# A change to a kernel

A Trainium2 kernel in raw Bass. Each change is traced through the code before it is run; then its result is given, and at the end why.

## The inputs

The reference program's inputs, by name, type and shape:

~~~text
x: float32 [1250, 512]
src: int32 [20000]
dst: int32 [20000]
edge_type_2: int32 [20000]
edge_type_8: int32 [20000]
edge_weight: float32 [20000]
L0_gnn_W: float32 [512, 1024]
L0_gnn_b: float32 [512]
L1_gnn_W: float32 [512, 512]
L1_gnn_a_src: float32 [8, 64]
L1_gnn_a_dst: float32 [8, 64]
L1_gnn_et_emb: float32 [8, 8]
L1_gnn_ln_gamma: float32 [512]
L1_gnn_ln_beta: float32 [512]
L2_gnn_W_self: float32 [512, 512]
L2_gnn_W_neigh: float32 [512, 512]
L2_gnn_bias: float32 [512]
L2_gnn_gamma: float32 [512]
L2_gnn_beta: float32 [512]
L3_gnn_basis1: float32 [30, 512, 512]
L3_gnn_att1: float32 [2, 30]
L3_gnn_gate_w1: float32 [2, 512, 1]
L3_gnn_root1: float32 [512, 512]
L3_gnn_bias1: float32 [512]
L3_gnn_basis2: float32 [30, 512, 512]
L3_gnn_att2: float32 [2, 30]
L3_gnn_gate_w2: float32 [2, 512, 1]
L3_gnn_root2: float32 [512, 512]
L3_gnn_bias2: float32 [512]
~~~

## The kernel

This version passes the check below. Parts that the changes do not touch are left out, as marked.

~~~python
import concourse.bass as bass
from concourse import mybir
from contextlib import ExitStack
import numpy as np
F32, BF16, I32 = mybir.dt.float32, mybir.dt.bfloat16, mybir.dt.int32
F32R, F16 = mybir.dt.float32r, mybir.dt.float16
ALU, ACT, AX = mybir.AluOpType, mybir.ActivationFunctionType, mybir.AxisListType
P = 128
N, E, D = 1250, 20000, 512
NB = -(-N // P)
NP = NB * P
EP, T = 125, 160
GT = 16
LB = 4
HI, LO = NP >> LB, 1 << LB
KO = HI + LO
PAIRS = E // 256 + NB
SLOTS = 2 * PAIRS
REL = 2
BUCKETS = REL * NB
SRC_PAIRS = -(-((E + BUCKETS * (P - 1)) // P + NB) // 16) * 8
# ... lines 22 to 27 stand in the diff
        nc.clear_and_free_semaphores(taken)
        nc.all_engine_barrier(sem_only=True)
    ctx.callback(give_back)
    def sem(what):
        taken.append(nc.alloc_semaphore(name=f"{name}_{what}_{nc.next_id()}"))
        return taken[-1]
    return sem
def chain(eng, sem):
    count = [0]
    def link(ins):
        count[0] += 1
        ins.then_inc(sem, 1)
        eng.wait_ge(sem, count[0])
    return link
def wait(eng, sem, value):
    if isinstance(value, int) and value <= 0:
        return
    eng.wait_ge(sem, value)
def peeled(eng, n, body, first=1, last=0):
    for i in range(first):
        body(i)
    with eng.Fori(first, n - last) as i:
        body(i)
    for i in range(n - last, n):
        body(i)
def is_first(i):
    return isinstance(i, int) and i == 0
def lagged(eng, steps, width, works, last=0):
    most = max(lag for lag, _ in works)
    def step(i):
        for u in range(width):
            for lag, work in works:
                back = -((u - lag) // width)
                if not (isinstance(i, int) and i < back):
                    work(i - back, u - lag + back * width)
    peeled(eng, steps, step, first=1 + most // width, last=last)
    for n in range(most):
        for lag, work in works:
            if n < lag:
                at = steps * width + n - lag
                work(at // width, at % width)
def constants():
    m = np.arange(HI)
    hb = P // LO
    c = {}
    c["ident"] = np.eye(P)
    e = np.arange(P)
    c["earlier"] = (e[None, :] < e[:, None]) * 1.0
# ... lines 76 to 81 stand in the diff
    c["head_of_feature"] = (feature // DH == np.arange(H)[None, None, :]).reshape(P, -1) * 1.0
    def on_his(a):
        return np.concatenate([a, np.zeros((P - HI, a.shape[1]))])
    same = m[:, None] // hb == m[None, :] // hb
    c["same_block"] = on_his(same * 1.0)
    c["lower_in_block"] = on_his((same & (m[:, None] < m[None, :])) * 1.0)
    c["first_of_lower_block"] = on_his(((m[:, None] % hb == 0) & (m[:, None] // hb < m[None, :] // hb)) * 1.0)
    c["block_head"] = on_his(np.tile(((m % hb == 0) & (m > 0))[:, None] * 1.0, (1, P)))
    cols, at = [], {}
    n = 0
    for k, v in c.items():
        at[k] = (n, n + v.shape[1])
        n += v.shape[1]
        cols.append(v)
    return np.concatenate(cols, 1).astype(np.float32), at
CONSTS, CAT = constants()
class Const:
    def __init__(self, tile):
        self.t = tile
# ... lines 101 to 170 stand in the diff
        ki = sb("key_int", [EP, T], I32)
        ti = sb("int_tmp", [EP, T], I32)
        hif = sb("hi_f", [EP, T], F32)
        lof = sb("lo_f", [EP, T], F32)
        onehot = sb("onehot", [EP, T, KO], BF16)
        onehotT = sb("onehotT", [KO, T, EP], BF16)
        cnt = sb("cnt", [HI, LO, T], F32)
        inc = sb("inc", [HI, LO, T], F32)
        pre = sb("prefix_parts", [HI, 2, LO, T], BF16)
        rankin = sb("rank_in_tile", [EP, T], F32)
        rankto = sb("rank_to_tile", [EP, T], F32)
# ... lines 182 to 186 left out
        with ExitStack() as c1:
# ... lines 188 to 193 left out
            transposed, counted, moved = sem("transposed"), sem("counted"), sem("moved")
# ... lines 195 to 223 left out
            def _(pe):
                def turn(g, _):
                    pe.wait_ge(onehots_ready, g * 2 + 2)
                    wait(pe, moved, g * 3)
# ... lines 228 to 239 left out
                def compare(g, _):
                    pe.wait_ge(moved, g * 3 + 2)
# ... lines 242 to 250 left out
            def _(act):
                with act.Fori(0, G) as g:
                    for w in range(2):
                        act.wait_ge(transposed, g * 2 + (w + 1))
                        nc.scalar.copy(
                            onehotT[:, bass.ds(g * GT + w * 8, 8), :], pt[:, w, :, 0:EP]).then_inc(moved, 1)
                    act.wait_ge(counted, g + 1)
                    nc.scalar.copy(cnt[:, :, bass.ds(g * GT, GT)].rearrange("p l t -> p t l"),
                                   pc[:, :, :]).then_inc(moved, 1)
        with ExitStack() as c1:
            sem = stage_semaphores(nc, c1, name)
            ps = c1.enter_context(nc.psum_tensor(f"{name}_pS", [HI, 4], F32))
# ... lines 263 to 270 left out
            def _(v):
# ... lines 272 to 296 left out
                with v.Fori(0, T // GT // 2) as g:
                    for w in range(2):
                        v.wait_ge(gathered, g * 2 + (w + 1))
                        nc.vector.tensor_tensor(
                            tmp[:, :, :, :], pg[:, w, :, :, :],
                            onehot[:, bass.ds(g * 2 * GT + w * GT, GT), HI:KO].unsqueeze(2).to_broadcast([EP, GT, 2, LO]),
                            ALU.mult).then_inc(taken, 1)
# ... lines 304 to 319 left out
            def _(pe):
# ... lines 321 to 332 left out
                def step(g):
                    for w in range(2):
                        wait(pe, taken, g * 2 + (w - 1))
                        for u in range(GT):
                            t = g * 2 * GT + (w * GT + u)
                            oh = onehotT[0:HI, bass.ds(t, 1), :].rearrange("p a n -> p (a n)")
                            ins = nc.tensor.matmul(
                                pg[:, w, u, :, :].rearrange("p n l -> p (n l)"), oh,
                                pre[:, :, :, bass.ds(t, 1)].rearrange("p n l a -> p (n l a)"), start=True, stop=True)
                        ins.then_inc(gathered, 1)
                peeled(pe, T // GT // 2, step)
def bucket_edges(nc, name, C, key, rel, packed, pair_block, tile_bucket, tile_bank, bucket_end, pos_p, pos_s, value):
    with ExitStack() as ctx:
        sb = lambda n, s, d: ctx.enter_context(nc.sbuf_tensor(f"{name}_{n}", s, d))
        sem = stage_semaphores(nc, ctx, name)
# ... lines 348 to 350 left out
        before = sb("before", [EP, BUCKETS, T], F32)
# ... lines 352 to 368 left out
        def _(v):
# ... lines 370 to 415 left out
            link(nc.vector.tensor_tensor(
                atleast[:, :, :], C.f("pair_start", 1).unsqueeze(1).to_broadcast([1, NB - 1, SRC_PAIRS]),
                start[0:1, 1:NB, 0].unsqueeze(2).to_broadcast([1, NB - 1, SRC_PAIRS]), ALU.is_ge))
            link(nc.vector.tensor_reduce(block_of[:, :], atleast[:, :, :].rearrange("p b j -> p j b"), AX.X, ALU.add))
            nc.vector.tensor_copy(pair_block, block_of[:, :])
            link(nc.vector.tensor_scalar(first_tile[:, :], starts[0:1, :], 1.0 / P, None, ALU.mult))
            nc.vector.tensor_copy(bucket_end[:, 0:BUCKETS - 1], first_tile[:, 1:BUCKETS])
            nc.vector.memset(bucket_end[:, BUCKETS - 1:BUCKETS], SRC_SLOTS)
            link(nc.vector.tensor_tensor(
                tile_after[:, :, :], C.f("iota_slot", 1).unsqueeze(1).to_broadcast([1, BUCKETS - 1, SRC_SLOTS]),
                first_tile[:, 1:BUCKETS].unsqueeze(2).to_broadcast([1, BUCKETS - 1, SRC_SLOTS]), ALU.is_ge))
# ... lines 427 to 429 left out
            link(nc.vector.tensor_scalar(tile_bucket, bucket_of[:, :], 1.0, None, ALU.add))
        @block.tensor
        def _(pe):
            pe.wait_ge(counted, 1)
            nc.tensor.matmul(pC[0:EP, 0, :], C.f("earlier", EP)[:, 0:EP], count[:, :], start=True, stop=True)
            nc.tensor.matmul(pC[:, 1, :], ones[:, :], count[:, :], start=True, stop=True,
                             skip_group_check=True).then_inc(summed, 1)
def place_edges(nc, name, C, slots, pos_p, pos_s, value, extra, sorted_out, basis=None):
    values = [0] if extra is None else [0, 1]
    RING, STEP = 4, 8 if basis is None else T // Basis.STEPS
    with ExitStack() as c1:
        sem = stage_semaphores(nc, c1, name)
        onp = c1.enter_context(nc.sbuf_tensor(f"{name}_onehot_p", [EP, RING, P], F32))
        ons = c1.enter_context(nc.sbuf_tensor(f"{name}_onehot_s", [EP, RING, 2, slots], F32))
        po = c1.enter_context(nc.psum_tensor(f"{name}_pO", [P, 2, D], F32))
        built, placed = sem("built"), sem("placed")
        if basis:
            basis.begin(c1, sem)
        block = c1.enter_context(nc.Block())
        if basis:
            @block.sync
            def _(sp):
                basis.load(sp)
            @block.scalar
            def _(act):
                basis.store(act)
        @block.vector
        def _(v):
# ... lines 458 to 463 stand in the diff
                    wait(v, placed, i * STEP + (u + 1 - RING))
                    nc.vector.tensor_scalar(onp[:, k, :], C.f("iota_p", EP), pos_p[:, bass.ds(t, 1)], None,
                                            ALU.is_equal)
                    if extra is not None:
                        nc.vector.tensor_scalar(ons[:, k, 1, :], C.f("iota_slot", EP)[:, 0:slots], pos_s[:, bass.ds(t, 1)],
                                                extra[:, bass.ds(t, 1)], ALU.is_equal, ALU.mult)
                    nc.vector.tensor_scalar(ons[:, k, 0, :], C.f("iota_slot", EP)[:, 0:slots], pos_s[:, bass.ds(t, 1)],
                                            value[:, bass.ds(t, 1)], ALU.is_equal, ALU.mult).then_inc(built, 1)
            peeled(v, T // STEP, step)
            v.wait_ge(placed, T)
            for n in values:
# ... lines 475 to 495 stand in the diff
NSTEP = PAIRS // BODYP
def attention_pass(nc, name, C, table, idx, loc, pair_block, acc, weight, side):
    ns = H + 1
    with ExitStack() as ctx:
        sb = lambda n, s, d: ctx.enter_context(nc.sbuf_tensor(f"{name}_{n}", s, d))
        ps = lambda n, s, d: ctx.enter_context(nc.psum_tensor(f"{name}_{n}", s, d))
        sem = stage_semaphores(nc, ctx, name)
        rows = sb("rows", [P, BODYP, 2, D], F32)
        ohr = sb("onehot_ring", [P, 4, 2, P], F32)
        pS, pN = ps("pS", [P, 4, D], F32), ps("pN", [P, 4, D], F32)
        got = [sem(f"got{q}") for q in range(BODYP)]
        zeroed, built, weighted = sem("zeroed"), sem("onehot_built"), sem("weighted")
# ... lines 508 to 518 left out
        def _(v):
            nc.vector.memset(acc[:, :, :], 0.0).then_inc(zeroed, 1)
            nc.vector.memset(side[:, :, :], 0.0).then_inc(zeroed, 1)
            v.wait_ge(zeroed, 2)
            def build(i, u):
                wait(v, summed, i * BODYP + (u - 3))
                nc.vector.tensor_tensor(
                    ohr[:, u % 4, :, :], C.f("iota_p").unsqueeze(1).to_broadcast([P, 2, P]),
                    loc[:, bass.ds(i * 16 + u * 2, 2)].unsqueeze(2).to_broadcast([P, 2, P]),
                    ALU.is_equal).then_inc(built, 1)
            def multiply(i, u):
                v.wait_ge(got[u], (i + 1) * 32)
                r = rows[:, u, :, :].rearrange("p s (h d) -> p s h d", h=H)
                nc.vector.tensor_tensor(
                    r, r, weight[:, bass.ds(i * 16 + u * 2, 2), 0:H].unsqueeze(3).to_broadcast([P, 2, H, DH]),
                    ALU.mult).then_inc(weighted, 1)
# ... lines 535 to 546 left out
        def _(pe):
            def scatter(i, u):
                j = i * BODYP + u
                pe.wait_ge(built, j + 1)
# ... lines 551 to 563 left out
def count_edges(nc, name, C, loc, dst, tile_bucket, tile_bank, bucket_end, counts):
    RING, U = 4, 8
    with ExitStack() as ctx:
        sb = lambda n, s, d: ctx.enter_context(nc.sbuf_tensor(f"{name}_{n}", s, d))
        sem = stage_semaphores(nc, ctx, name)
# ... lines 569 to 573 left out
        iota_ready, zeroed, built, done, taken, emptied = (
            sem("iota_ready"), sem("zeroed"), sem("built"), sem("done"), sem("taken"), sem("emptied"))
        block = ctx.enter_context(nc.Block())
        @block.vector
        def _(v):
            nc.vector.memset(zero[:, :], 0.0).then_inc(zeroed, 1)
# ... lines 580 to 584 left out
            def build(i, u):
                t = i * U + u
                wait(v, done, t + 2 - RING)
                nc.vector.tensor_scalar(ohs[:, u % RING, :], iota_lo[:, :], loc[:, bass.ds(t, 1)], None, ALU.is_equal)
                nc.vector.tensor_scalar(ohd[:, u % RING, :], iota[:, :], dst[:, bass.ds(t, 1)], None, ALU.is_equal
                                        ).then_inc(built, 1)
            lagged(v, SRC_SLOTS // U, U, [(0, build)])
        @block.tensor
        def _(pe):
            pe.sem_inc(done, 1)
            def step(i):
                group = bass.ds(i * U, U)
                _, turn = nc.values_load_multi_w_load_instructions(
                    tile_bucket[0:1, group], (mybir.EngineType.PE,), min_val=1, max_val=BUCKETS,
                    skip_runtime_bounds_check_because="a sum of as many comparisons")
                _, bank = nc.values_load_multi_w_load_instructions(
                    tile_bank[0:1, group], (mybir.EngineType.PE,), min_val=0, max_val=1,
                    skip_runtime_bounds_check_because="a single bit")
                for u in range(U):
                    pe.wait_ge(emptied, turn[u] & 31)
                    pe.wait_ge(built, i * U + (u + 1))
                    for a, b in CH:
                        ins = nc.tensor.matmul(flat(pA[:, bass.ds(bank[u], 1), a:b]), ohs[:, u % RING, :],
                                               ohd[:, u % RING, a:b], start=False, stop=True, skip_group_check=True)
                    ins.then_inc(done, 1)
            peeled(pe, SRC_SLOTS // U, step)
        @block.scalar
        def _(act):
# ... lines 613 to 616 left out
            act.wait_ge(zeroed, 1)
# ... lines 618 to 628 left out
def store_counts(nc, name, ident, counts, both, by_target):
    with ExitStack() as ctx:
        sb = lambda n, s, d: ctx.enter_context(nc.sbuf_tensor(f"{name}_{n}", s, d))
        sem = stage_semaphores(nc, ctx, name)
# ... lines 633 to 635 left out
        added, laid, moved, moved_last = sem("added"), sem("laid"), sem("moved"), sem("moved_last")
        stored = [sem(f"stored{k}") for k in range(2)]
        block = ctx.enter_context(nc.Block())
        @block.tensor
        def _(pe):
            for k in range(BUCKETS):
                wait(pe, moved, k - 1)
# ... lines 643 to 648 left out
        def _(act):
            for k in range(BUCKETS):
                b, r = k // REL, k % REL
                if r == 0:
                    wait(act, stored[b % 2], b // 2 * 32)
                act.wait_ge(laid, k + 1)
                nc.scalar.copy(turned[:, b % 2, r, 0:2 * D], pT[:, k % 2, 0:2, :].rearrange("p a n -> p (a n)")
                               ).then_inc(moved, 1)
        @block.vector
        def _(v):
            for k in range(BUCKETS):
                b, r = k // REL, k % REL
                if r == 0:
                    wait(v, stored[b % 2], b // 2 * 32)
# ... lines 663 to 665 left out
                nc.vector.tensor_copy(turned[:, b % 2, r, 2 * D:NP], pT[:, k % 2, 2, 0:NP - 2 * D]).then_inc(moved_last, 1)
        @block.sync
        def _(sp):
            for b in range(NB):
                rows = slice(b * P, (b + 1) * P)
                sp.wait_ge(added, b + 1)
                sp.dma_start(both[rows, :], total[:, b % 2, :].bitcast(F32)).then_inc(stored[b % 2], 16)
                sp.wait_ge(moved, (b + 1) * REL)
                sp.wait_ge(moved_last, (b + 1) * REL)
                sp.dma_start(by_target[rows, :], turned[:, b % 2, :, :].rearrange("p r n -> p (r n)").bitcast(F32)
                             ).then_inc(stored[b % 2], 16)
            for k in range(2):
                sp.wait_ge(stored[k], NB // 2 * 32)
def edge_convolution(nc, name, C, identb, p_parts, q_table, idx, loc, pair_block, acc):
    RING, FR = BODYP, mybir.dt.float32r
    with ExitStack() as ctx:
        sb = lambda n, s, d: ctx.enter_context(nc.sbuf_tensor(f"{name}_{n}", s, d))
        ps = lambda n, s, d: ctx.enter_context(nc.psum_tensor(f"{name}_{n}", s, d))
        sem = stage_semaphores(nc, ctx, name)
# ... lines 685 to 691 left out
        got = [sem(f"got{q}") for q in range(RING)]
        built, turned, turned_out, widened = (
# ... lines 694 to 697 left out
        def _(pool):
            for j in range(SRC_PAIRS):
                q = j % RING
                wait(pool, summed, j + 1 - RING)
# ... lines 702 to 705 left out
        def _(v):
            def build(i, u):
# ... lines 708 to 710 left out
                nc.vector.tensor_tensor(
                    ohb[:, u % 4, :, :], C.f("iota_p").unsqueeze(1).to_broadcast([P, 2, P]),
                    loc[:, bass.ds(i * 16 + u * 2, 2)].unsqueeze(2).to_broadcast([P, 2, P]),
                    ALU.is_equal).then_inc(built, 1)
# ... lines 715 to 728 left out
        def _(act):
            def evacuate(i, u):
# ... lines 731 to 733 left out
                nc.scalar.copy(ohT[:, u % 2, :, :], pT[:, u % 2, 0:2, :]).then_inc(turned_out, 1)
                wait(act, summed, j + (1 - RING))
                nc.scalar.copy(ohf[:, u, :, :], ohb[:, u % 4, :, :]).then_inc(widened, 1)
# ... lines 737 to 741 left out
        def _(pe):
            def turn(i, u):
                j = i * BODYP + u
                pe.wait_ge(built, j + 1)
# ... lines 746 to 770 left out
class BlockChain:
    def __init__(self, eng, sem, waited):
        self.eng, self.sem, self.waited, self.length = eng, sem, waited, None
# ... lines 774 to 779 left out
    def __call__(self, ins):
        self.count += 1
        ins.then_inc(self.sem, 1)
        self.eng.wait_ge(self.sem, self.base + self.count)
    def take_wait(self):
        self.eng.sem_inc(self.waited, 1)
class Normal:
    def __init__(self, nc, ctx, sem, name, per_block):
        sb = lambda n, w: ctx.enter_context(nc.sbuf_tensor(f"{name}_{n}", [P, w], F32))
# ... lines 789 to 806 left out
def node_stage(nc, name, X, ident, prepare, n_stats, weights, save, targets, narrow=None,
               keep_xT=None, ahead=None):
    nw = len(weights)
    with ExitStack() as ctx:
        sb = lambda n, s, d: ctx.enter_context(nc.sbuf_tensor(f"{name}_{n}", s, d))
        sem = stage_semaphores(nc, ctx, name)
# ... lines 813 to 819 left out
        py = ctx.enter_context(nc.psum_tensor(f"{name}_pY", [P, 2, nw, D], F32))
# ... lines 821 to 826 left out
        stored = [sem(f"stored{k}") for k in range(2)]
# ... lines 828 to 833 left out
        def two_behind(eng, first, second):
            def step(i):
                for k in range(2):
                    first(i * 2 + k, k)
                    if not is_first(i):
                        second(i * 2 + (k - 2), k, i - 1)
# ... lines 840 to 871 left out
        if ahead:
            @block.gpsimd
            def _(pool):
                def step(i):
                    for k in range(2):
                        b = i * 2 + k
                        wait(pool, normed, b - 1)
                        pool.sem_inc(s_pool, 1)
                        ahead[1](b, k).then_inc(went_ahead, 1)
# ... lines 881 to 883 left out
        def _(pe):
# ... lines 885 to 890 left out
            def multiply(b, k):
                pe.wait_ge(xcopied, b + 1)
                if n_dve:
                    wait(pe, dve_out, b - 1)
                wait(pe, act_out, b - 1)
                for w in range(nw):
                    for c in range(4):
                        ins = nc.tensor.matmul(py[:, k, w, :], xt[:, k, c, :], weights[w][0][:, c, :],
                                               start=c == 0, stop=c == 3)
                if narrow:
                    wait(pe, gated, b)
                    for c in range(4):
                        ins = nc.tensor.matmul(pn[:, k, :], xt[:, k, c, :], narrow[0][:, c, :],
                                               start=c == 0, stop=c == 3)
                ins.then_inc(multiplied, 1)
            def step(i):
                for k in range(2):
                    turn(i * 2 + k, k)
                    if k or not is_first(i):
                        multiply(i * 2 + (k - 1), 1 - k)
# ... lines 911 to 913 left out
        def _(act):
            def copy_x(b, k):
# ... lines 916 to 919 left out
                nc.scalar.copy(xt[:, k, :, :], pt[:, :, :]).then_inc(xcopied, 1)
                if save:
                    nc.scalar.copy(flat(X[:, bass.ds(b, 1), :]), xn[:, k, :]).then_inc(saved, 1)
            def finish(b, k, rounds):
# ... lines 924 to 931 left out
                if on_act:
                    wait(act, stored[k], rounds * (16 * len(tabled)))
# ... lines 934 to 938 left out
            def step(i):
                for k in range(2):
                    normal.roots(act, i * 2 + k)
                    if not is_first(i):
                        finish(i * 2 + (k - 2), k, i - 1)
                    copy_x(i * 2 + k, k)
# ... lines 945 to 948 left out
        def _(sp):
            with sp.Fori(0, NB // 2) as i:
                for k in range(2):
# ... lines 952 to 956 left out
                    for w in tabled:
                        sp.dma_start(targets[w][bass.ds(rows, P), :], yr[:, k, w, :]).then_inc(stored[k], 16)
            for k in range(2):
                sp.wait_ge(stored[k], NB // 2 * 16 * len(tabled))
class Normal3:
    def __init__(self, nc, ctx, sem, name, n_stats):
        sb = lambda n, w: ctx.enter_context(nc.sbuf_tensor(f"{name}_{n}", [P, NB, n_stats, w], F32))
# ... lines 964 to 989 left out
class Banks:
# ... lines 991 to 996 left out
    def at(self, g):
# ... lines 998 to 1000 left out
class Projection:
# ... lines 1002 to 1006 left out
        self.first = banks.reserve(NB * self.nw)
# ... lines 1008 to 1014 left out
    def copy(self, act, b):
        at = self.base + b
        act.wait_ge(self.turned, at + 1)
        wait(act, self.multiplied, at - 1)
        self.nc.scalar.copy(self.xt[:, b % 2, :, :], self.pt[:, :, :]).then_inc(self.copied, 1)
    def multiply(self, pe, b):
        pe.wait_ge(self.copied, self.base + b + 1)
        for w, weights in enumerate([s[0] for s in self.split] + [self.own[0]]):
            g = self.first + b * self.nw + w
            self.banks.wait_free(pe, g)
            for c in range(4):
                ins = self.nc.tensor.matmul(self.banks.at(g), self.xt[:, b % 2, c, :], weights[:, c, :],
                                            start=c == 0, stop=c == 3)
        ins.then_inc(self.multiplied, 1)
# ... lines 1029 to 1045 left out
class Aggregation:
    def __init__(self, nc, stage, relations, banks, number, sems, count_rows, parts):
        self.nc, self.base, self.relations, self.banks, self.number = nc, stage * NB, relations, banks, number
        self.loaded, self.summed = sems
        self.count_rows, self.parts = count_rows, parts
        self.first = banks.reserve(NB)
    def load(self, sp, b):
        wait(sp, self.summed, self.base + b - 1)
        sp.dma_start(self.number[:, b % 2, 0:self.relations * NB, :].bitcast(F32), self.count_rows(b)
                     ).then_inc(self.loaded[b % 2], 16)
    def sum(self, pe, b, source):
        K = self.relations * NB
        pe.wait_ge(self.loaded[b % 2], ((self.base + b) // 2 + 1) * 16)
        self.banks.wait_free(pe, self.first + b)
# ... lines 1060 to 1068 left out
def dense_layers(nc, name, C, X, acc, side, V, W, part, gate_rows, product, edges_to, edges_from,
# ... lines 1070 to 1072 left out
    with ExitStack() as ctx:
        sb = lambda n, s, d: ctx.enter_context(nc.sbuf_tensor(f"{name}_{n}", s, d))
        sem = stage_semaphores(nc, ctx, name)
# ... lines 1076 to 1080 left out
        banks = Banks(ctx.enter_context(nc.psum_tensor(f"{name}_pY", [P, Banks.COUNT, D], F32)), sem("emptied"))
# ... lines 1082 to 1086 left out
        loaded, summed = [sem(f"loaded{k}") for k in range(2)], sem("summed")
        fetched, stored = sem("fetched"), sem("stored")
# ... lines 1089 to 1107 left out
        def _(sp):
# ... lines 1109 to 1123 left out
            for b in range(NB):
                sp.wait_ge(finished, 2 * NB + b + 1)
                n = min(P, N - b * P)
                sp.dma_start(out[b * P:b * P + n, :], held[0:n, b, :]).then_inc(stored, 16)
            sp.wait_ge(stored, 16 * NB)
# ... lines 1129 to 1280 left out
class TurnWeights:
    def __init__(self, nc, name, ident, pairs):
        self.nc, self.name, self.ident, self.pairs = nc, name, ident, pairs
    def begin(self, ctx, sem):
# ... lines 1285 to 1287 left out
        self.loaded = [sem(f"weights_loaded{k}") for k in range(2)]
        self.turned, self.copied = sem("weights_turned"), sem("weights_copied")
    def load(self, sp):
        for m, (w, _) in enumerate(self.pairs):
            wait(sp, self.turned, (m - 1) * 4)
            sp.dma_start(self.raw[:, m % 2, :, :], w.rearrange("(c p) i -> p c i", p=P)).then_inc(self.loaded[m % 2], 16)
    def turn(self, pe):
        for m in range(len(self.pairs)):
            pe.wait_ge(self.loaded[m % 2], (m // 2 + 1) * 16)
# ... lines 1297 to 1303 left out
    def copy(self, act):
        for m, (_, out) in enumerate(self.pairs):
            for ic in range(4):
                g = m * 4 + ic
                act.wait_ge(self.turned, g + 1)
                self.nc.scalar.copy(out[:, ic, :], self.pt[:, g % 2, :, :].rearrange("p o n -> p (o n)")
                                    ).then_inc(self.copied, 1)
GS = 4
# ... lines 1312 to 1317 left out
def edge_scores(nc, name, C, identb, est, edt, src_lo, src_block, loc, pair_block, es_out, ed_out,
                emb, types, weight, factor):
    U = 4
    STEPS = SLOTS // GS // U
    with ExitStack() as ctx:
        sb = lambda n, s, d: ctx.enter_context(nc.sbuf_tensor(f"{name}_{n}", s, d))
        ps = lambda n, s, d: ctx.enter_context(nc.psum_tensor(f"{name}_{n}", s, d))
        sem = stage_semaphores(nc, ctx, name)
# ... lines 1326 to 1339 left out
        built, turned, copied, looked = sem("built"), sem("turned"), sem("copied"), sem("looked")
# ... lines 1341 to 1361 left out
        def _(v):
# ... lines 1363 to 1366 left out
            def build(i, u):
                wait(v, turned, i * U + (u - 1))
                s = bass.ds((i * U + u) * GS, GS)
                for n, col in ((0, src_lo), (1, loc)):
                    nc.vector.tensor_tensor(oh[:, u % 2, n, :, :],
                                            C.f("iota_p").unsqueeze(1).to_broadcast([P, GS, P]),
                                            col[:, s].unsqueeze(2).to_broadcast([P, GS, P]),
                                            ALU.is_equal).then_inc(built, 1)
                wait(v, masked, i * U + (u - U + 1))
                nc.vector.tensor_tensor(ohb[:, u, :, :],
                                        C.f("iota_p")[:, 0:NB].unsqueeze(1).to_broadcast([P, GS, NB]),
                                        src_block[:, s].unsqueeze(2).to_broadcast([P, GS, NB]),
                                        ALU.is_equal).then_inc(built, 1)
            def mask(i, u):
                g = i * U + u
                v.wait_ge(built, g * 3 + 3)
# ... lines 1383 to 1386 left out
                nc.vector.tensor_tensor(
                    mine[:, u % 2, :, :, :],
                    pl[:, u % 2, 0:ES].rearrange("p (s b h) -> p s h b", h=H, b=NB),
                    ohb[:, u, :, :].unsqueeze(2).to_broadcast([P, GS, H, NB]), ALU.mult).then_inc(masked, 1)
# ... lines 1391 to 1395 left out
            def step(i):
                for u in range(U):
                    build(i, u)
                    for lag, work in ((2, mask), (3, take)):
                        if u >= lag:
                            work(i, u - lag)
                        elif not isinstance(i, int):
                            work(i - 1, U + u - lag)
# ... lines 1404 to 1410 left out
        def _(act):
            def step(i):
                for u in range(U):
                    g = i * U + u
                    act.wait_ge(turned, g + 1)
                    wait(act, looked, g - 1)
                    nc.scalar.copy(ohT[:, u % 2, :, :, :], pT[:, u % 2, :, :, :]).then_inc(copied, 1)
            peeled(act, STEPS, step)
        @block.tensor
        def _(pe):
            pe.wait_ge(tables, 1)
            def turn(i, u):
                g = i * U + u
                pe.wait_ge(built, g * 3 + 2)
# ... lines 1425 to 1444 left out
            def step(i):
                for u in range(U):
                    turn(i, u)
                    if u:
                        look(i, u - 1)
                    elif not isinstance(i, int):
                        look(i - 1, U - 1)
# ... lines 1452 to 1454 left out
L = SLOTS // PAIRS * P
def attention_weights(nc, name, C, es, ed, factor, loc, block_f, wt, turner):
    with ExitStack() as ctx:
        sb = lambda n, s, d: ctx.enter_context(nc.sbuf_tensor(f"{name}_{n}", s, d))
# ... lines 1459 to 1461 left out
        first = sb("e_and_carried", [PAIRS, H, L], F32)
# ... lines 1463 to 1476 left out
        sem = stage_semaphores(nc, ctx, name)
# ... lines 1478 to 1506 left out
        def _(v):
# ... lines 1508 to 1516 left out
            nc.vector.tensor_tensor(scored[:, :, 0:H], es[:, :, :], factor[:, :, :], ALU.mult).then_inc(scored_ready, 1)
# ... lines 1518 to 1562 left out
        def _(pe):
            turner.turn(pe)
            pe.wait_ge(scored_ready, 1)
            for c in range(EC):
                by_pair = scored[:, :, c].rearrange("p (j q) -> p q j", q=2)
                for q in range(2):
                    at = c % 2 * L + q * P
# ... lines 1570 to 1581 left out
            for h in range(H):
                for q in range(2):
                    at = (h % 2 * 2 + q) * PAIRS
                    ins = nc.tensor.transpose(pT[:, h // 2, at:at + PAIRS], t1[:, h, q * P:(q + 1) * P],
# ... lines 1586 to 1591 left out
    link(nc.vector.tensor_single_scalar(itmp[:, 1, :], v, 255, ALU.bitwise_and))
    link(nc.vector.tensor_scalar(loc[:, :], itmp[:, 1, :], 1.0, None, ALU.subtract))
    for out, shift, mask in outs:
        link(nc.vector.tensor_scalar(itmp[:, 1, :], v, shift, mask, ALU.logical_shift_right, ALU.bitwise_and))
        link(nc.vector.tensor_copy(out, itmp[:, 1, :]))
def gnn(nc, ins, consts, out):
    dram = lambda n, s: nc.dram_tensor(n, s, F32, kind="Internal").ap()
# ... lines 1599 to 1605 stand in the diff
        keep = lambda n, s, d: top.enter_context(nc.sbuf_tensor(n, s, d))
        C = Const(keep("const_table", [P, CONSTS.shape[1]], F32))
        identb = keep("identb", [P, P], BF16)
        ends = ("src", "dst")
        n_pairs = {"src": SRC_PAIRS, "dst": PAIRS}
        pairs = {k: keep(f"pair_block_{k}", [1, n_pairs[k]], I32) for k in ends}
        block_of_pair = keep("block_of_pair", [P, PAIRS], F32)
# ... lines 1613 to 1616 left out
        basis = [Basis(nc, f"basis{l}", ins[f"L3_gnn_basis{l + 1}"], ins[f"L3_gnn_att{l + 1}"], tab[f"w{l + 1}"])
                 for l in range(2)]
        with ExitStack() as ctx:
            sb = lambda n, s, d: ctx.enter_context(nc.sbuf_tensor(n, s, d))
            raw = sb("edge_ints", [EP, 4, T], I32)
            fld = sb("edge_fields", [EP, 6, T], F32)
            SRC, DST, T2, T8, WT, REL1 = range(6)
            with ExitStack() as c1:
# ... lines 1625 to 1628 left out
                def _(sp):
                    for n, k in enumerate(("src", "dst", "edge_type_2", "edge_type_8")):
                        sp.dma_start(raw[:, n, :], ins[k].rearrange("(p t) -> p t", t=T)).then_inc(edges_in, 16)
                    sp.dma_start(fld[:, WT, :], ins["edge_weight"].rearrange("(p t) -> p t", t=T)).then_inc(edges_in, 16)
# ... lines 1633 to 1648 left out
            bucket_edges(nc, "src", C, f(SRC), f(REL1), [(f(DST), 1 << SH1)], pairs["src"][:, :], tile_bucket[:, :],
                         tile_bank[:, :], bucket_end[:, :], pos_p, pos_s, value)
# ... lines 1651 to 1654 left out
            with ExitStack() as c1:
                counts = c1.enter_context(nc.sbuf_tensor("counts", [P, NB, REL, NP], F32))
                dst = c1.enter_context(nc.sbuf_tensor("dst_of_src", [P, SRC_SLOTS], F32))
# ... lines 1658 to 1671 left out
        W = [keep(f"weights{n}", [P, 4, D], F32) for n in range(3)]
# ... lines 1673 to 1676 left out
        with ExitStack() as ctx:
# ... lines 1678 to 1721 left out
            def _(v):
# ... lines 1723 to 1727 left out
                nc.vector.tensor_tensor(
                    a_heads[:, :, :, :],
                    C.f("head_of_feature").rearrange("p (c h) -> p c h", c=4).unsqueeze(2).to_broadcast([P, 4, 2, H]),
                    a_in[:, :, :].unsqueeze(3).to_broadcast([P, 4, 2, H]), ALU.mult).then_inc(a_spread, 1)
# ... lines 1732 to 1739 left out
        with ExitStack() as ctx:
            p_parts = [ctx.enter_context(nc.sbuf_tensor(f"p_{n}", [P, NB, D], mybir.dt.float32r))
                       for n in ("high", "low")]
            node_stage(nc, "n0", X, C.f("ident"), take_x, 0,
                       [(W[0], "bias_split", (V["L0_gnn_b"], p_parts)), (W[1], "table", None)], False,
                       [None, tab["q"]])
            edge_convolution(nc, "e0", C, identb, p_parts, tab["q"], idx["q"], loc["src"], pairs["src"], acc)
# ... lines 1747 to 1751 left out
        node_stage(nc, "n1", X, C.f("ident"), norm_of_sum, 1, [(W[2], "table", None)], True, [tab["h"]],
                   narrow=(score_w, (est, edt)))
        with ExitStack() as ctx:
            es, ed, factor = (ctx.enter_context(nc.sbuf_tensor(f"edge_{n}", [P, SLOTS, H], F32))
                              for n in ("e_src", "e_dst", "factor"))
            edge_scores(nc, "scores", C, identb, est, edt, src_lo, src_block, loc["dst"], pairs["dst"], es, ed,
                        ins["L1_gnn_et_emb"], types[:, :], weight[:, :], factor)
            turner = TurnWeights(nc, "w2", C.f("ident"), [(ins["L2_gnn_W_neigh"], W[0]), (ins["L2_gnn_W_self"], W[1])])
            attention_weights(nc, "att", C, es, ed, factor, loc["dst"][:, :], block_of_pair[:, :],
                              wt, turner)
# ... lines 1762 to 1768 stand in the diff
            return ins[f"L3_gnn_gate_w{l + 1}"][r, :, :].rearrange("f a -> (f a)").partition_broadcast(P)
        gate_rows = [[vec[:, 2 * l + r, :] for r in range(REL)] for l in range(2)]
        dense_layers(nc, "dense", C, X, acc, side, V, W, part, gate_rows, vec[:, 4:6, :], edges_to, edges_from,
                     rel_weights, gate_source, out)
_INS = ["x", "src", "dst", "edge_type_2", "edge_type_8", "edge_weight", "L0_gnn_W", "L0_gnn_b", "L1_gnn_W",
        "L1_gnn_a_src", "L1_gnn_a_dst", "L1_gnn_et_emb", "L1_gnn_ln_gamma", "L1_gnn_ln_beta", "L2_gnn_W_self",
# ... lines 1775 to 1777 left out
def kernel(**inputs):
# ... lines 1779 to 1784 left out
    consts = nc.dram_tensor("constants", CONSTS.shape, _mybir.dt.float32, kind="ExternalInput").ap()
    for name in _INS:
        a = _np.ascontiguousarray(inputs[name])
        arrays[f"in_{name}"] = a
        aps[name] = nc.dram_tensor(f"in_{name}", a.shape, _mybir.dt.from_np(a.dtype), kind="ExternalInput").ap()
    out = nc.dram_tensor("out", (N, D), _mybir.dt.float32, kind="ExternalOutput").ap()
# ... lines 1791 to 1793 left out
~~~

## The check

Each version is built for the chip and then run in the instruction-level simulator with its race detector on. The run must end, and the outputs must be finite and agree with the reference within bounds. A version can fail by a data race, a semaphore race, a deadlock, NaN or inf, wrong values, a read of memory that it has not written, or a refusal by the build. The simulator fills memory that was never written with NaN and refuses most reads of bytes that still belong to an earlier tile.

## Change 1, to the kernel above

~~~diff
--- before.py
+++ after.py
@@ -22,6 +22,8 @@
 SRC_SLOTS = 2 * SRC_PAIRS
 assert SRC_PAIRS * 2 >= (E + BUCKETS * (P - 1)) // P + NB
 H, DH = 8, 64
+BASES = 30
+BCH, BGR, BW = 16, 8, 4096
 def stage_semaphores(nc, ctx, name):
     taken = []
     def give_back():
@@ -76,6 +78,7 @@
     c["iota_hi"] = np.tile(np.arange(HI), (P, 1))
     c["iota_lo"] = np.tile(np.arange(LO), (P, 1))
     c["iota_p"] = np.tile(np.arange(P), (P, 1))
+    c["chunk_of_row"] = (e[:, None] // BGR == np.arange(BCH)[None, :]) * 1.0
     c["pair_start"] = np.tile(np.arange(SRC_PAIRS) * 256, (P, 1))
     c["iota_slot"] = np.tile(np.arange(SRC_SLOTS), (P, 1))
     feature = np.arange(D // P)[None, :, None] * P + e[:, None, None]
@@ -101,70 +104,83 @@
     def f(self, name, parts=P):
         a, b = CAT[name]
         return self.t[0:parts, a:b]
-BASES = 30
-BCH = 4
-BW = 4096
 class Basis:
-    PIECES = D * D // BCH // BW
-    STEPS = PIECES // 2
+    GROUPS = -(-BASES // BGR)
+    PARTS = D * D // (BCH * BW)
+    STEPS = PARTS * GROUPS // 2
     def __init__(self, nc, name, basis, att, wtab):
         self.nc, self.name, self.att = nc, name, att
-        self.src = basis.rearrange("b i o -> b (i o)").rearrange("b (c f) -> c b f", c=BCH)
-        self.dst = wtab
+        self.src = basis.rearrange("b i o -> b (i o)").rearrange("b (f c w) -> c b f w", c=BCH, w=BW)
+        self.dst = wtab.rearrange("r (f c w) -> r c f w", c=BCH, w=BW)
     def begin(self, ctx, sem):
-        nc, K = self.nc, BCH * BASES
+        nc, K = self.nc, BCH * BGR
         sb = lambda n, s, d: ctx.enter_context(nc.sbuf_tensor(f"{self.name}_{n}", s, d))
-        self.mix = sb("mix", [K, 32], F32)
+        self.of_row = sb("att_of_row", [K, self.GROUPS, REL], F32)
+        self.mix = sb("mix", [K, self.GROUPS, REL, BCH], F32)
         self.piece = sb("piece", [K, 2, BW], F32)
         self.wout = sb("wout", [P, 2, 2, D], F32)
         self.ps = ctx.enter_context(nc.psum_tensor(f"{self.name}_ps", [P, 4, D], F32))
-        self.zeroed, self.mixed = sem("mix_zeroed"), sem("mix_in")
+        self.zeroed, self.att_in, self.mixed = sem("att_zeroed"), sem("att_in"), sem("mix_in")
         self.loaded = [sem(f"basis_loaded{k}") for k in range(2)]
         self.stored = [sem(f"basis_stored{k}") for k in range(2)]
         self.used, self.moved = sem("piece_used"), sem("basis_moved")
+    def first(self, g):
+        return min(g * BGR, BASES - BGR)
     def clear_mix(self):
-        self.nc.vector.memset(self.mix[:, :], 0.0).then_inc(self.zeroed, 1)
+        self.nc.vector.memset(self.of_row[:, :, :], 0.0).then_inc(self.zeroed, 1)
+    def make_mix(self, v, chunk_of_row):
+        v.wait_ge(self.att_in, 16 * BCH * self.GROUPS)
+        shape = [BCH * BGR, self.GROUPS * REL, BCH]
+        self.nc.vector.tensor_tensor(self.mix[:, :, :, :].rearrange("p g r c -> p (g r) c"),
+                                     self.of_row[:, :, :].rearrange("p g r -> p (g r)").unsqueeze(2).to_broadcast(shape),
+                                     chunk_of_row.unsqueeze(1).to_broadcast(shape), ALU.mult).then_inc(self.mixed, 1)
     def load(self, eng):
         eng.wait_ge(self.zeroed, 1)
+        def piece(m):
+            k, g, f = m % 2, m % self.GROUPS, m // self.GROUPS
+            wait(eng, self.used, m - 1)
+            eng.dma_start(self.piece[:, k, :], self.src[:, self.first(g):self.first(g) + BGR, f, :]
+                          ).then_inc(self.loaded[k], 16)
+        for m in range(2):
+            piece(m)
         with self.nc.allow_non_contiguous_dma("60 attention weights, once"):
-            for c in range(BCH):
+            for g in range(self.GROUPS):
+                for c in range(BCH):
+                    n = min(BGR, BASES - g * BGR)
+                    eng.dma_start(self.of_row[(c + 1) * BGR - n:(c + 1) * BGR, g, :],
+                                  self.att[:, g * BGR:g * BGR + n].rearrange("r b -> b r")).then_inc(self.att_in, 16)
+        for m in range(2, self.PARTS * self.GROUPS):
+            piece(m)
+    def start_multiply(self, pe):
+        pe.wait_ge(self.mixed, 1)
+    def multiply(self, pe, m):
+        k, g, f = m % 2, m % self.GROUPS, m // self.GROUPS
+        pe.wait_ge(self.loaded[k], (m // 2 + 1) * 16)
+        if g == 0:
+            wait(pe, self.moved, (f - 1) * 2)
+        for s in range(2):
+            for q in range(4):
+                at = (s * 4 + q) * D
+                ins = self.nc.tensor.matmul(self.ps[32 * q:32 * q + 32, f % 2 * 2 + s, :],
+                                            self.mix[:, g, :, :].rearrange("p r c -> p (r c)"),
+                                            self.piece[:, k, at:at + D], start=g == 0, stop=g == self.GROUPS - 1,
+                                            skip_group_check=True)
+        ins.then_inc(self.used, 1)
+    def store(self, act):
+        for f in range(self.PARTS):
+            k = f % 2
+            act.wait_ge(self.used, (f + 1) * self.GROUPS)
+            wait(act, self.stored[k], f // 2 * 16 * 4 * REL)
+            for s in range(2):
+                self.nc.scalar.copy(self.wout[:, k, s, :], self.ps[:, k * 2 + s, :]).then_inc(self.moved, 1)
+            act.wait_ge(self.moved, (f + 1) * 2)
+            for q in range(4):
                 for r in range(REL):
-                    eng.dma_start(self.mix[c * BASES:(c + 1) * BASES, r * BCH + c:r * BCH + c + 1],
-                                  self.att[r:r + 1, :].rearrange("r b -> b r")).then_inc(self.mixed, 16)
-        def step(i):
-            for k in range(2):
-                wait(eng, self.used, (i * 2 + (k - 1)) * 2)
-                for c in range(BCH):
-                    eng.dma_start(self.piece[c * BASES:(c + 1) * BASES, k, :],
-                                  self.src[c, :, bass.ds((i * 2 + k) * BW, BW)]).then_inc(self.loaded[k], 16)
-        peeled(eng, self.STEPS, step)
-    def start_multiply(self, pe):
-        pe.wait_ge(self.mixed, 16 * BCH * REL)
-    def multiply(self, pe, i, k):
-        pe.wait_ge(self.loaded[k], (i + 1) * (16 * BCH))
-        for s in range(2):
-            wait(pe, self.moved, i * 4 + (k * 2 + s - 3))
-            for q in range(4):
-                f = (s * 4 + q) * D
-                ins = self.nc.tensor.matmul(self.ps[32 * q:32 * q + 32, k * 2 + s, :], self.mix[:, :],
-                                            self.piece[:, k, f:f + D], start=True, stop=True,
-                                            skip_group_check=True)
-            ins.then_inc(self.used, 1)
-    def store(self, act):
-        def step(i):
-            for k in range(2):
-                wait(act, self.stored[k], i * 64)
-                for s in range(2):
-                    act.wait_ge(self.used, i * 4 + (k * 2 + s + 1))
-                    self.nc.scalar.copy(self.wout[:, k, s, :], self.ps[:, k * 2 + s, :]).then_inc(self.moved, 1)
-                act.wait_ge(self.moved, i * 4 + (k * 2 + 2))
-                for q in range(4):
-                    act.dma_start(
-                        self.dst[:, bass.ds((i * 2 + k) * BW, BW)].rearrange("r (s f) -> r s f", s=2)[:, :, q * D:(q + 1) * D],
-                        self.wout[32 * q:32 * q + REL * BCH, k, :, :]).then_inc(self.stored[k], 16)
-        peeled(act, self.STEPS, step)
+                    act.dma_start(self.dst[r, :, f, :].rearrange("c (s q o) -> c s q o", s=2, q=4)[:, :, q, :],
+                                  self.wout[32 * q + r * BCH:32 * q + (r + 1) * BCH, k, :, :]
+                                  ).then_inc(self.stored[k], 16)
         for k in range(2):
-            act.wait_ge(self.stored[k], self.STEPS * 64)
+            act.wait_ge(self.stored[k], self.PARTS // 2 * 16 * 4 * REL)
 def sort_edges(nc, name, C, identb, key, packed, pair_block, block_f, pos_p, pos_s, value):
     with ExitStack() as ctx:
         sb = lambda n, s, d: ctx.enter_context(nc.sbuf_tensor(f"{name}_{n}", s, d))
@@ -458,6 +474,8 @@
             if basis:
                 basis.clear_mix()
             def step(i):
+                if basis and is_first(i):
+                    basis.make_mix(v, C.f("chunk_of_row"))
                 for u in range(STEP):
                     k = u % RING
                     t = i * STEP + u
@@ -475,21 +493,16 @@
                 nc.vector.tensor_copy(sorted_out[n], po[:, n, 0:slots])
         @block.tensor
         def _(pe):
-            def step(i, first=False, last=False):
-                for u in range(STEP):
-                    pe.wait_ge(built, i * STEP + (u + 1))
-                    for n in values:
-                        ins = nc.tensor.matmul(po[:, n, 0:slots], onp[:, u % RING, :], ons[:, u % RING, n, :],
-                                               start=first and u == 0, stop=last and u == STEP - 1)
-                    ins.then_inc(placed, 1)
-                    if basis and u % (STEP // 2) == STEP // 2 - 1:
-                        if first and u < STEP // 2:
-                            basis.start_multiply(pe)
-                        basis.multiply(pe, i, u // (STEP // 2))
-            step(0, first=True)
-            with pe.Fori(1, T // STEP - 1) as i:
-                step(i)
-            step(T // STEP - 1, last=True)
+            for t in range(T):
+                pe.wait_ge(built, t + 1)
+                for n in values:
+                    ins = nc.tensor.matmul(po[:, n, 0:slots], onp[:, t % RING, :], ons[:, t % RING, n, :],
+                                           start=t == 0, stop=t == T - 1)
+                ins.then_inc(placed, 1)
+                if basis and t % (STEP // 2) == STEP // 2 - 1:
+                    if t < STEP // 2:
+                        basis.start_multiply(pe)
+                    basis.multiply(pe, t // (STEP // 2))
 def flat(ap):
     return ap.rearrange("p a n -> p (a n)")
 BODYP = 8
@@ -1599,7 +1612,7 @@
     edges_to, edges_from = dram("tab_edges_to", [NP, NP]), dram("tab_edges_from", [NP, REL * NP])
     tab = {n: dram(f"tab_{n}", s) for n, s in {
         "q": [NP, D], "h": [NP, D],
-        "w1": [REL * BCH, D * D // BCH], "w2": [REL * BCH, D * D // BCH]}.items()}
+        "w1": [REL, D * D], "w2": [REL, D * D]}.items()}
     VECS = ["L0_gnn_b", "L1_gnn_ln_gamma", "L1_gnn_ln_beta", "L2_gnn_bias", "L2_gnn_gamma", "L2_gnn_beta",
             "L3_gnn_bias1", "L3_gnn_bias2"]
     with ExitStack() as top:
@@ -1762,7 +1775,7 @@
         attention_pass(nc, "e1", C, tab["h"], idx["h"], loc["dst"], pairs["dst"], acc, wt, side)
         part = keep("parts", [P, REL, 2, NB, D], F32R)
         def rel_weights(l):
-            return [(W[r][:, :, :], tab[f"w{l + 1}"][r * BCH:(r + 1) * BCH, :].rearrange("c (p o) -> p c o", o=D))
+            return [(W[r][:, :, :], tab[f"w{l + 1}"][r, :].rearrange("(c p o) -> p c o", p=P, o=D))
                     for r in range(REL)] + [
                         (W[2][:, :, :], ins[f"L3_gnn_root{l + 1}"].rearrange("(c p) o -> p c o", p=P))]
         def gate_source(l, r):
~~~

### Trace

1. Hunks in order.
   - Globals `BASES = 30`, `BCH, BGR, BW = 16, 8, 4096`, now placed above `constants()`; of these only `BGR` is new, and `BCH` was 4.
   - New constant column block `chunk_of_row`, [128, 16].
   - `Basis` rewritten. Buffers: `of_row`, `mix`, `piece`, `wout`, `ps`. Semaphores: `zeroed`, `att_in`, `mixed`, `loaded`, `stored`, `used`, `moved`. `make_mix` is new.
   - `place_edges` vector: `make_mix` at the head of step 0.
   - `place_edges` PE: the loop is unrolled over `t`; `multiply` takes one index.
   - DRAM tables `w1`, `w2` become [2, 262144].
   - `rel_weights` reads one row of the table.

2. Globals and constants. `constants()` uses `BGR`, `BCH` and `e`; the globals precede it and `e = np.arange(P)` stands above the new line. `P // BGR` = 16 = `BCH`, so each of the 128 rows has exactly one 1. The table grows by 64 bytes per partition, and `const_table` takes its width from `CONSTS.shape[1]`. Offsets in `CAT` are recomputed, so other names do not shift wrongly. How the table is loaded is left out.

3. Loop counts. `GROUPS` = 4, `PARTS` = 262144 / 65536 = 4, `STEPS` = 8. In `place_edges`, `STEP` = 160 // 8 = 20. PE calls `multiply(pe, t // 10)` at t = 9, 19, ..., 159, giving m = 0..15, which is `PARTS * GROUPS` = 16 pieces. `start_multiply` is called only at t = 9. With no basis `STEP` is 8, and `basis and ...` short-circuits.

4. Does the one-hot ring still match between engines? Vector writes slot `u % 4`; PE reads `t % 4` with t = i*STEP + u. STEP is 20 or 8, both multiples of 4, so the slots agree. Vector at t = 4 waits `placed` >= 1, so slot 0 is free by then; PE waits `built` >= t + 1. `start` at t = 0 and `stop` at 159 match the old chain.

5. Startup: can `make_mix` stall everything? Vector runs `clear_mix` (zeroed = 1), then step(0), where `is_first(0)` holds because `peeled` passes the Python integer 0. It waits `att_in` >= 16*16*4 = 1024. Sync waits `zeroed` >= 1, issues pieces 0 and 1, whose thresholds m - 1 are -1 and 0 and are skipped by `wait`, and then issues 4 * 16 = 64 attention DMAs. None of these needs PE or a later vector instruction, so the wait ends. In the Fori body `i` is no integer, so `make_mix` is traced once.

6. Is the `att_in` count ambiguous? The Trainium skill's DMA page says only the full count shows all data landed, and that intermediate values say nothing about which bytes have. Here 64 * 16 = 1024 is the total, so no partial arrival can meet it.

7. `of_row` coverage. For g = 0..2, n = 8 and the destination is rows 8c..8c+7. For g = 3, n = 6: rows 8c+2..8c+7 receive `att[:, 24:30]`, and rows 8c, 8c+1 stay at the memset zero. `first(3)` = min(24, 22) = 22, so the piece holds bases 22..29 and offset 2 is base 24. Bases 22 and 23 are multiplied by zero, so no double count. Memset before the DMAs is ordered by `zeroed`; the reading vector instruction is ordered behind the DMAs by `att_in`. Source and destination are both [n, 2]; the strided source sits under `allow_non_contiguous_dma`.

8. `make_mix` operands. Output view [128, 8, 16]; `of_row` as [128, 8] spread to [128, 8, 16]; `chunk_of_row` [128, 16] spread over dim 1. All are F32 in SBUF and start at partition 0, so the different-quadrant hang on the skill's vector page does not arise. Every element of `mix` is written. PE reads it after `mixed` >= 1.

9. Piece load. The source view is `b (f c w) -> c b f w`, sliced to [16, 8, 4096]; the destination `piece[:, k, :]` is [128, 4096]. Element order gives partition 8c + b, the same as in `of_row` and `chunk_of_row`. Does the differing rank get refused? Both sides hold 524288 elements, and the SBUF side takes its partitions from dim 0 alone, as the hardware wants. The skill's account of engine choice takes each side's slowest dim separately, 16 and 128, so unequal dims are no hardware fault. Whether the builder demands equal shapes is not shown; this stays open as a residual risk.

10. Piece ring. Piece m waits `used` >= m - 1; `used` rises once per multiply, so piece 2 waits for multiply 0, piece 9 for multiply 7 and piece 15 for multiply 13, each the last reader of that slot. Multiply m waits `loaded[m % 2]` >= (m // 2 + 1) * 16: m = 0 gives 16, m = 15 gives 128 = 8 loads. Only one load per `loaded[k]` is in flight, since the next waits for a multiply that consumed the previous one.

11. Accumulation in PSUM. The stationary operand is [128, 32], output row r*16 + c, at partitions 32q, bank `f % 2 * 2 + s`. `start` is at g = 0 and `stop` at g = 3. Eight chains are open together. Could one `start` clear another? The skill's PSUM page limits the clear to the bank times the written quadrants; the eight (s, q) pairs occupy eight different bank-quadrants. `po` is another tensor of two whole banks, so its long chain is untouched; six banks in total.

12. Reuse of banks. f = 2 at g = 0 waits `moved` >= 2, both copies of f = 0; f = 3 waits 4. f = 1 needs nothing, as it uses banks 2 and 3. ACT waits `used` >= (f + 1) * 4: 4, 8, 12, 16, each on the last matmul of g = 3; PE matmuls complete in program order. While ACT reads banks 0 and 1, PE writes 2 and 3, so no collision.

13. Store. ACT at f = 2 waits `stored[0]` >= 128 = 8 DMAs * 16 from f = 0; the final wait is 256 for each k, two parts each. `act.wait_ge(self.moved, (f + 1) * 2)` precedes the DMAs. Source rows 32q + 16r .. +16 are [16, 2, 512]; the destination `c (s q o)` at q is [16, 2, 512]. The multiply offset (s*4 + q)*512 is that same order.

14. Table and reader. A value lands at flat index f*65536 + c*4096 + w in row r, which is the source's own order i*512 + o. `rel_weights` splits the row as `(c p o)` with p = 128, o = 512, so i = c*128 + p, the same form as the root matrix. The old `r * BCH` rows are gone from both sides.

15. Deadlock over the whole stage: Sync waits on PE and vector, vector on Sync and PE, PE on Sync, vector and ACT, ACT on PE, its own copies and its own stores. At m = 8 PE waits `moved` >= 2, which needs `used` >= 4, reached at m = 3. No cycle.

16. Space. `mix` goes from 128 to 512 bytes, `of_row` adds 32; `piece` and `wout` keep their sizes. The growth is small. One more semaphore is taken from the stage helper.

17. Weighing. No race, miscount or wrong index was found. The riskiest new access is the accumulation over four groups into banks that ACT also evacuates, closed by `wait(pe, self.moved, (f - 1) * 2)` and `act.wait_ge(self.used, (f + 1) * self.GROUPS)`. The remaining doubt is a builder refusal of the [16, 8, 4096] to [128, 4096] load. The forecast is a pass.

Verdict before the run: it passes the check (chance of passing: 83 in 100).

### Result

The version passed the check.

## Why change 1 passed

A near version failed with a data race:

~~~text
RaceCondition: Single-core race (core 0)
WRITE(src_onehot_p) without proper synchronization with prior op READ(src_onehot_p) which is PE instruction #11, but this WRITE is only synchronized with PE instructions through #9.
Prior Instruction I-574 :  PE Matmult wait:S[src_built_216]>=9 out=[dt.float32@src_pO_set:[[1024, 128], [1, 192]]] in=[dt.float32@src_onehot_s_set:[[1536, 125], [1, 192]], dt.float32@src_onehot_p_set:[[512, 125], [1, 128]]] start_tensor_calc=False stop_tensor_calc=False tile_size=(128, 128) tile_position=(0, 0)  update:S[src_placed_217]++1
[cut]
~~~

From that version to this one:

~~~diff
--- before.py
+++ after.py
@@ -453,5 +453,5 @@
 def place_edges(nc, name, C, slots, pos_p, pos_s, value, extra, sorted_out, basis=None):
     values = [0] if extra is None else [0, 1]
-    RING, STEP = 4, 8 if basis is None else T // (2 * Basis.STEPS)
+    RING, STEP = 4, 8 if basis is None else T // Basis.STEPS
     with ExitStack() as c1:
         sem = stage_semaphores(nc, c1, name)
@@ -494,17 +494,14 @@
         @block.tensor
         def _(pe):
-            def step(i, first=False, last=False):
-                for u in range(STEP):
-                    pe.wait_ge(built, i * STEP + (u + 1))
-                    for n in values:
-                        ins = nc.tensor.matmul(po[:, n, 0:slots], onp[:, u % RING, :], ons[:, u % RING, n, :],
-                                               start=first and u == 0, stop=last and u == STEP - 1)
-                    ins.then_inc(placed, 1)
-            for i in range(T // STEP):
-                step(i, i == 0, i == T // STEP - 1)
-                if basis:
-                    if i == 0:
+            for t in range(T):
+                pe.wait_ge(built, t + 1)
+                for n in values:
+                    ins = nc.tensor.matmul(po[:, n, 0:slots], onp[:, t % RING, :], ons[:, t % RING, n, :],
+                                           start=t == 0, stop=t == T - 1)
+                ins.then_inc(placed, 1)
+                if basis and t % (STEP // 2) == STEP // 2 - 1:
+                    if t < STEP // 2:
                         basis.start_multiply(pe)
-                    basis.multiply(pe, i)
+                    basis.multiply(pe, t // (STEP // 2))
 def flat(ap):
     return ap.rearrange("p a n -> p (a n)")
~~~

The easiest place to break is the one-hot ring. The vector engine writes slot `k = u % RING`, but its wait, `wait(v, placed, i * STEP + (u + 1 - RING))`, counts in t: it proves only that PE has finished edge column t - 4. That protects the slot only if its previous use was at t - 4 or earlier, so `STEP` must be a multiple of `RING` = 4. Here `T // Basis.STEPS` = 160 // 8 = 20, so `u % 4` equals `t % 4` across every step boundary, and PE reads `t % RING`.

The near version had `T // (2 * Basis.STEPS)` = 10. At i = 1, u = 0 (t = 10) the vector engine writes slot 0 after `placed` >= 7, which covers t = 0 to 6. Slot 0 was last used at u = 8, t = 8. The message shows that read: I-574 waits `src_built_216` >= 9, which is t = 8, and is PE instruction #11, with synchronization only through #9, two matmuls earlier (t = 6). The writer is not printed; t = 10 is the likely one.

In the passing version `multiply` still runs every 10 columns, through `STEP // 2`, without shortening the ring's step. The rule comes from the code; the message confirms it.

The trace in hindsight. The forecast was right. Step 4 decided it: 20 and 8 are multiples of 4, so the slot is t % 4 for both engines. It ran the wait only at t = 4, inside the first step; the near version fails at a step boundary, likely t = 10, though its engines also agree on slots. The same fact closes that: at t = 20 slot 0 was last used at t = 16, and `placed` >= 17 covers it. Step 17 named the four-group PSUM accumulation as riskiest; the near run points to the ring instead. Step 9 left open whether the builder takes a [16, 8, 4096] source for a [128, 4096] destination; the pass settles that for the build. A run on a chip: not run.

To carry over. When a change resizes an unrolled step whose ring slot comes from the in-step index while the wait counts across steps, check that the step is a multiple of the ring, and run the wait by hand across the first step boundary.
